# A change to a kernel

A Trainium2 kernel in raw Bass for eight cores. Each change is traced through the code before it is run; then its result is given, and at the end why.

## The inputs

From the reference program:

~~~python
kernel_name = 'mk_seq_postln_d1_jaxref_4096_8fc910'
def setup_inputs(seed: int = 0):
    np.random.seed(seed)
    _w = jnp.asarray
    def _L0_attn_setup():
        import jax, jax.numpy as jnp
        import numpy as np
        import math
        D_MODEL = 2048
        D_STATE = 16
        EXPAND = 2
        D_INNER = D_MODEL * EXPAND
        DT_RANK = math.ceil(D_MODEL / 16)
        BATCH, SEQ_LEN = (2, 512)
        key = jax.random.key(seed)
        ks = jax.random.split(key, 6)
        x = jax.random.normal(ks[0], (BATCH, SEQ_LEN, D_INNER), dtype=jnp.float32)
        A_log = jnp.log(jax.random.uniform(ks[1], (D_INNER, D_STATE), minval=0.5, maxval=16.0, dtype=jnp.float32))
        D = jnp.ones((D_INNER,), dtype=jnp.float32)
        x_proj_w = 0.02 * jax.random.normal(ks[2], (DT_RANK + 2 * D_STATE, D_INNER), dtype=jnp.float32)
        dt_init_std = DT_RANK ** (-0.5)
        dt_proj_w = jax.random.uniform(ks[3], (D_INNER, DT_RANK), minval=-dt_init_std, maxval=dt_init_std, dtype=jnp.float32)
        dt = jnp.exp(jax.random.uniform(ks[4], (D_INNER,), dtype=jnp.float32) * (math.log(0.1) - math.log(0.001)) + math.log(0.001))
        dt = jnp.clip(dt, 0.0001, None)
        dt_proj_b = dt + jnp.log(-jnp.expm1(-dt))
        return {'x': x, 'A_log': A_log, 'D': D, 'x_proj_w': x_proj_w, 'dt_proj_w': dt_proj_w, 'dt_proj_b': dt_proj_b}
    _L0_attn_in = _L0_attn_setup()
    def _L0_ffn_setup():
        import jax, jax.numpy as jnp
        import numpy as np
        QMAX = 127.0
        key = jax.random.key(seed)
        k1, k2 = jax.random.split(key)
        input_act = jax.random.normal(k1, (4, 2048, 4096), dtype=jnp.float32)
        weight = jax.random.normal(k2, (4096, 4096), dtype=jnp.float32) * 0.02
        return {'input_act': input_act, 'weight': weight}
    _L0_ffn_in = _L0_ffn_setup()
    _d = {
        "L0_attn_x": _L0_attn_in["x"],
        "L0_attn_A_log": _L0_attn_in["A_log"],
        "L0_attn_D": _L0_attn_in["D"],
        "L0_attn_x_proj_w": _L0_attn_in["x_proj_w"],
        "L0_attn_dt_proj_w": _L0_attn_in["dt_proj_w"],
        "L0_attn_dt_proj_b": _L0_attn_in["dt_proj_b"],
        "L0_ffn_weight": _L0_ffn_in["weight"],
    }
    _x0 = _d["L0_attn_x"]
    _d["L0_attn_x"] = jax.random.normal(jax.random.fold_in(jax.random.key(seed), 1), (4, 2048, 4096), dtype=_x0.dtype)
    del _x0
    return _d
~~~

## The kernel

This version passes the check below. Parts that the changes do not touch are left out, as marked.

~~~python
from contextlib import ExitStack
import numpy as np
import concourse.bass as bass
import concourse.mybir as mybir
from concourse.bass_utils import run_bass_kernel_spmd
F32 = mybir.dt.float32
BF16 = mybir.dt.bfloat16
F16 = mybir.dt.float16
AF = mybir.ActivationFunctionType
OP = mybir.AluOpType
AX = mybir.AxisListType
MAGIC = 1536.0
EPS = 1e-5
def _build(D, P, L, N, R):
    assert D == 4096 and P == 1024 and L == 1024 and N == 16 and R == 128
    T = P + L
    NT = D // 128
    G = NT * N
    NC8 = L // 128
    XP = R + 2 * N
    NB = D // 128
    NJ = D // 512
    nc = bass.Bass("TRN2", target_bir_lowering=False)
    def dram_in(name, shape, dt=F32):
        return nc.dram_tensor(name, shape, dt, kind="ExternalInput").ap()
    xT = dram_in("xT", [D, T])
# ... lines 27 to 34 left out
    identh_in = dram_in("identh", [128, 128], F16)
    identf_in = dram_in("identf", [128, 128])
    out_hbm = nc.dram_tensor("out", [L, D], F32, kind="ExternalOutput").ap()
    yT_hbm = nc.dram_tensor("yT_st", [L, D], BF16).ap()
    d_hbm = nc.dram_tensor("d_st", [L, D], F32).ap()
    r_hbm = nc.dram_tensor("r_st", [L, D], F32).ap()
    es = ExitStack()
    with es:
        def sem(name):
            return es.enter_context(nc.semaphore(name))
        l_small, l_xw, l_dw = sem("l_small"), sem("l_xw"), sem("l_dw")
        l_x = [sem(f"l_x{k}") for k in range(4)]
        l_w = [sem(f"l_w{k}") for k in range(5)]
        l_h = [sem(f"l_h{k}") for k in range(6)]
        l_u = sem("l_u")
        l_xt = [sem(f"l_xt{k}") for k in range(2)]
        l_yst = [sem(f"l_yst{k}") for k in range(2)]
        l_xe = [sem(f"l_xe{k}") for k in range(2)]
        l_ye = sem("l_ye")
# ... lines 54 to 57 left out
        l_rl = [sem(f"l_rl{k}") for k in range(4)]
        l_out = [sem(f"l_out{k}") for k in range(4)]
        p_xproj, p_bt = sem("p_xproj"), sem("p_bt")
        p_dtp, p_c, p_O, p_y = sem("p_dtp"), sem("p_c"), sem("p_O"), sem("p_y")
        p_T, p_F, p_w = sem("p_T"), sem("p_F"), sem("p_w")
        v_xw, v_xc, v_A, v_bc, v_dtin = sem("v_xw"), sem("v_xc"), sem("v_A"), sem("v_bc"), sem("v_dtin")
        v_BT, v_dg, v_dD = sem("v_BT"), sem("v_dg"), sem("v_dD")
        v_R, v_c, v_O = sem("v_R"), sem("v_c"), sem("v_O")
        v_z, v_nm, v_am, v_qs = sem("v_z"), sem("v_nm"), sem("v_am"), sem("v_qs")
        v_wam, v_wqs, v_ev = sem("v_wam"), sem("v_wqs"), sem("v_ev")
        v_tiny = sem("v_tiny")
# ... lines 69 to 71 left out
        a_exp, a_ln = sem("a_exp"), sem("a_ln")
        a_E, a_dA, a_y = sem("a_E"), sem("a_dA"), sem("a_y")
        a_ssq, a_rs, a_q = sem("a_ssq"), sem("a_rs"), sem("a_q")
        a_wr = sem("a_wr")
        a_wq, a_ev, a_sq, a_fr = sem("a_wq"), sem("a_ev"), sem("a_sq"), sem("a_fr")
        g_dw, g_up, g_uo, g_x, g_w = sem("g_dw"), sem("g_up"), sem("g_uo"), sem("g_x"), sem("g_w")
        g_d, g_eps = sem("g_d"), sem("g_eps")
        def sb(stack, name, cols, dt=F32, parts=128):
            return stack.enter_context(nc.sbuf_tensor(name, [parts, cols], dt))
        def pst(stack, name, cols, dt=F32):
            return stack.enter_context(nc.psum_tensor(name, [128, cols], dt))
        identb = sb(es, "identb_sb", 128, BF16)
# ... lines 84 to 115 left out
        ps_bc = pst(esX, "ps_bc", T)
        esX.close()
        esD = ExitStack()
        bcS = sb(esD, "bcS", T, BF16, 32)
        BT = sb(esD, "BT", 2 * NC8 * 32, BF16)
        diagB = sb(esD, "diagB", N * NC8 * 128, BF16)
        diagC = sb(esD, "diagC", N * NC8 * 128, BF16)
        ones = sb(esD, "ones", P, BF16)
        xt = [sb(esD, f"xt{k}", T) for k in range(2)]
        ebuf = sb(esD, "ebuf", 1024)
        dts = [sb(esD, f"dts{k}", T) for k in range(3)]
        tot = [sb(esD, f"tot{k}", 1) for k in range(2)]
        up = [sb(esD, f"up{k}", P, BF16) for k in range(2)]
        uo = sb(esD, "uo", L, BF16)
        uT = [sb(esD, f"uT{k}", L, BF16) for k in range(2)]
        x16 = [sb(esD, f"x16{k}", L, BF16) for k in range(2)]
        dD = [sb(esD, f"dD{k}", 128, BF16) for k in range(2)]
        Er = [sb(esD, f"Er{k}", P, BF16) for k in range(3)]
        wr = [sb(esD, f"wr{k}", P, BF16) for k in range(5)]
        wT = [sb(esD, f"wT{k}", P, BF16) for k in range(5)]
        dAr = [sb(esD, f"dAr{k}", L, BF16) for k in range(3)]
        hr = [sb(esD, f"hr{k}", L, BF16) for k in range(6)]
        hT = [sb(esD, f"hT{k}", L, BF16) for k in range(6)]
        carry = sb(esD, "carry", 2 * N)
        yT16 = [sb(esD, f"yT16{k}", L, BF16) for k in range(2)]
        ps_O = [pst(esD, f"ps_O{k}", L) for k in range(2)]
        ps_y = pst(esD, "ps_y", L)
        ps_dt = pst(esD, "ps_dt", 512)
        ps_c = pst(esD, "ps_c", 512)
# ... lines 145 to 161 left out
        rl = [Wn[k][:] for k in range(2)]
        rl += [slab[0][:, k * 2 * D : (k + 1) * 2 * D].bitcast(F32) for k in range(2)]
        PL = N + 5
        y_at, c_at = {}, {}
        for p in range(PL - 3, G):
            c_at.setdefault(p - PL + 3 + (p % N == 0), []).append(p)
        for k in range(G):
            y_at.setdefault(k - k % N + max(k % N + 3, 5 + (k % N) // 2), []).append(k)
        def sE(tt):
            return 2 * tt if tt < 4 else tt + 4
        def sW(b):
            return 2 * b + 1 if b < 4 else b + 8
        def kE(tt, grp):
            return 4 * sE(tt) + grp
        def kW(b, grp):
            return 4 * sW(b) + grp
        blk = es.enter_context(nc.Block())
        @blk.sync
        def _(sp):
# ... lines 181 to 187 left out
            for i in range(NT):
                k = i % 4
                if i >= 4:
                    if i % 2 == 0:
                        sp.wait_ge(v_xc, (i - 4) // 2 + 1)
                    else:
                        sp.wait_ge(a_xc, (i - 4) // 2 + 1)
                sp.dma_start(out=xld[k][:], in_=xT[i * 128 : (i + 1) * 128, :]).then_inc(l_x[k], 16)
                if i == 3:
                    sp.dma_start(out=dwf[:], in_=dtw_in[:]).then_inc(l_dw, 16)
            sp.wait_ge(p_xproj, NT)
            sp.wait_ge(g_dw, 1)
            for i in range(2):
                sp.dma_start(out=xt[i][:], in_=xT[i * 128 : (i + 1) * 128, :]).then_inc(l_xt[i], 16)
            def by_piece(t):
                return t[:].rearrange("p (c d) -> p c d", d=128)
            def turn_u(i):
                sp.wait_ge(g_uo, i + 1)
                if i >= 2:
                    sp.wait_ge(p_O, N * (i - 1))
                sp.dma_start(out=by_piece(uT[i % 2]), in_=uo[:], transpose=True).then_inc(l_u, 16)
            def turn_w(p):
                sp.wait_ge(g_w, p + 1)
                if p >= 5:
                    sp.wait_ge(p_c, p - 4)
                sp.dma_start(out=by_piece(wT[p % 5]), in_=wr[p % 5][:], transpose=True).then_inc(l_w[p % 5], 16)
            def turn_h(g):
                sp.wait_ge(v_O, g + 1)
                if g >= 6:
                    sp.wait_ge(p_y, g - 5)
                sp.dma_start(out=by_piece(hT[g % 6]), in_=hr[g % 6][:], transpose=True).then_inc(l_h[g % 6], 16)
            def store_y(i):
                sp.wait_ge(a_y, i + 1)
                sp.dma_start(
                    out=bass.AP(yT_hbm.tensor, i * 128, [[D, 128], [128 * D, NC8], [1, 128]]),
                    in_=yT16[i % 2][:],
                ).then_inc(l_yst[i % 2], 16)
            turn_u(0)
            for p in range(PL):
                turn_w(p)
            sp.wait_ge(g_x, 1)
            sp.dma_start(out=xt[0][:], in_=xT[2 * 128 : 3 * 128, :]).then_inc(l_xt[0], 16)
            for g in range(G):
                i, n = divmod(g, N)
                if g + PL < G:
                    turn_w(g + PL)
                turn_h(g)
                if n == 6 and i >= 1:
                    store_y(i - 1)
                if n == 8 and i + 1 < NT:
                    turn_u(i + 1)
                if n == 9 and i + 3 < NT:
                    sp.wait_ge(g_x, i + 2)
                    sp.dma_start(out=xt[(i + 3) % 2][:],
                                 in_=xT[(i + 3) * 128 : (i + 4) * 128, :]).then_inc(l_xt[(i + 3) % 2], 16)
            store_y(NT - 1)
            sp.wait_ge(a_y, NT)
            def load_x(tt):
                if tt >= 2:
                    sp.wait_ge(l_dst[tt % 2], 16 * (tt // 2))
                    sp.wait_ge(a_q, tt - 1)
                sp.dma_start(out=xe[tt % 2], in_=x_own[tt * 128 : (tt + 1) * 128, :]).then_inc(l_xe[tt % 2], 16)
            def load_y(tt):
                if tt >= 1:
                    sp.wait_ge(v_z, tt)
                sp.dma_start(out=ye[:], in_=yT_hbm[tt * 128 : (tt + 1) * 128, :]).then_inc(l_ye, 16)
# ... lines 254 to 281 left out
        def _(pe):
# ... lines 283 to 302 left out
            def dt_proj(i, c):
                if i == 0 and c == 0:
                    pe.wait_ge(v_dtin, 1)
                    pe.wait_ge(a_dtin, 1)
                    pe.wait_ge(g_dw, 1)
                if 4 * i + c > 0:
                    pe.wait_ge(a_exp, 4 * i + c)
                pe.matmul(ps_dt[:], dtw16[:, i * 128 : (i + 1) * 128], dtin[:, c * 512 : (c + 1) * 512],
                          start=True, stop=True).then_inc(p_dtp, 1)
            def last_state(p):
                i, n = divmod(p, N)
                if p == 0:
                    pe.wait_ge(v_BT, 1)
                if n == 0 and i >= 1:
                    pe.wait_ge(v_c, i)
                pe.wait_ge(l_w[p % 5], 16 * (p // 5 + 1))
                o = (i % 2) * N + n
                for c in range(NC8):
                    mm = pe.matmul(ps_c[:, o : o + 1], wT[p % 5][:, c * 128 : (c + 1) * 128],
                                   BT[:, c * 32 + n : c * 32 + n + 1], start=(c == 0), stop=(c == NC8 - 1))
                mm.then_inc(p_c, 1)
            def scan_input(g):
                i, n = divmod(g, N)
                if n == 0:
                    pe.wait_ge(l_u, 16 * (i + 1))
                if i == 0:
                    pe.wait_ge(v_dg, 2 * n + 1)
                if g >= 2:
                    pe.wait_ge(v_O, g - 1)
                for c in range(NC8):
                    o = (n * NC8 + c) * 128
                    mm = pe.matmul(ps_O[g % 2][:, c * 128 : (c + 1) * 128], uT[i % 2][:, c * 128 : (c + 1) * 128],
                                   diagB[:, o : o + 128], start=True, stop=True)
                mm.then_inc(p_O, 1)
            def sum_states(g):
                i, n = divmod(g, N)
                if n == 0:
                    if i >= 1:
                        pe.wait_ge(a_y, i)
                    pe.wait_ge(g_x, i + 1)
                    pe.wait_ge(v_dD, i + 1)
                    for c in range(NC8):
                        pe.matmul(ps_y[:, c * 128 : (c + 1) * 128], x16[i % 2][:, c * 128 : (c + 1) * 128],
                                  dD[i % 2][:], start=(c % 4 == 0), stop=False)
                if i == 0:
                    pe.wait_ge(v_dg, 2 * n + 2)
                pe.wait_ge(l_h[g % 6], 16 * (g // 6 + 1))
                for c in range(NC8):
                    o = (n * NC8 + c) * 128
                    mm = pe.matmul(ps_y[:, c * 128 : (c + 1) * 128], diagC[:, o : o + 128],
                                   hT[g % 6][:, c * 128 : (c + 1) * 128], start=False,
                                   stop=(n == N - 1 and c % 4 == 3))
                mm.then_inc(p_y, 1)
            for c in range(4):
                dt_proj(0, c)
            for c in range(4):
                dt_proj(1, c)
            for p in range(PL - 3):
                last_state(p)
            scan_input(0)
            for g in range(G + 3):
                i, n = divmod(g, N)
                if g + 1 < G:
                    scan_input(g + 1)
                for p in c_at.get(g, []):
                    last_state(p)
                for k in y_at.get(g, []):
                    sum_states(k)
                if i + 2 < NT and n in (0, 1, 4, 5):
                    dt_proj(i + 2, (0, 1, 4, 5).index(n))
            pe.wait_ge(a_y, NT)
            def free_T(k):
                if k >= 2:
                    if k % 2 == 0:
                        pe.wait_ge(v_ev, k // 2)
                    else:
                        pe.wait_ge(a_ev, k // 2)
# ... lines 380 to 449 left out
        def _(act):
# ... lines 451 to 461 left out
            def exp_dt(i, c):
                act.wait_ge(p_dtp, 4 * i + c + 1)
                if c % 2 == 0 and 2 * i + c // 2 > 0:
                    act.wait_ge(a_ln, 2 * i + c // 2)
                act.activation(ebuf[:, (c % 2) * 512 : (c % 2 + 1) * 512], ps_dt[:], AF.Exp,
                               bias=dtb[:, i : i + 1]).then_inc(a_exp, 1)
            def ln_dt(i, half):
                act.wait_ge(a_exp, 4 * i + 2 * half + 2)
                if half == 0:
                    if i >= 2:
                        act.wait_ge(v_R, i - 1)
                    if i >= 3:
                        act.wait_ge(a_E, N * (i - 2))
                    act.activation(dts[i % 3][:, 0:P], ebuf[:], AF.Ln, bias=1.0,
                                   accum_out=tot[i % 2][:]).then_inc(a_ln, 1)
                else:
                    if i >= 3:
                        act.wait_ge(a_dA, N * (i - 2))
                        act.wait_ge(g_uo, i - 2)
                    act.activation(dts[i % 3][:, P:T], ebuf[:], AF.Ln, bias=1.0).then_inc(a_ln, 1)
            def prepare(i):
                exp_dt(i, 0)
                exp_dt(i, 1)
                ln_dt(i, 0)
                exp_dt(i, 2)
                exp_dt(i, 3)
                ln_dt(i, 1)
            def decay_prefix(p):
                i, n = divmod(p, N)
                if n == 0:
                    act.wait_ge(v_R, i + 1)
                if p >= 3:
                    act.wait_ge(g_w, p - 2)
                act.activation(Er[p % 3][:], dts[i % 3][:, 0:P], AF.Exp,
                               scale=A_sb[:, p : p + 1]).then_inc(a_E, 1)
            def decay_own(g):
                i, n = divmod(g, N)
                if n == 0:
                    act.wait_ge(a_ln, 2 * i + 2)
                if g >= 3:
                    act.wait_ge(v_O, g - 2)
                act.activation(dAr[g % 3][:], dts[i % 3][:, P:T], AF.Exp,
                               scale=A_sb[:, g : g + 1]).then_inc(a_dA, 1)
            def evac_y(i):
                act.wait_ge(p_y, N * (i + 1))
                if i >= 2:
                    act.wait_ge(l_yst[i % 2], 16 * (i // 2))
                act.activation(yT16[i % 2][:], ps_y[:], AF.Copy).then_inc(a_y, 1)
            act.wait_ge(v_dtin, 1)
            act.wait_ge(g_dw, 1)
            act.wait_ge(v_A, 1)
# ... lines 513 to 547 left out
            def quant_x(tt):
                act.wait_ge(v_qs, tt + 1)
                act.activation(qb[sE(tt) % 2][:], xe[tt % 2], AF.Copy, scale=dqs[:, tt : tt + 1],
                               bias=MAGIC).then_inc(a_q, 1)
# ... lines 552 to 561 left out
            def evac_q(tt, grp):
                k = kE(tt, grp)
                act.wait_ge(p_T, k + 1)
                dst = bass.AP(xqT, grp * 8 * L + tt * 128, [[NT * L, 128], [L, 8], [1, 128]])
                act.activation(dst, ps_T[k % 2][:].rearrange("p (a b) -> p a b", b=128), AF.Copy,
                               bias=-MAGIC).then_inc(a_ev, 1)
# ... lines 568 to 576 left out
            def scale_rows(jg):
                act.wait_ge(p_w, jg + 1)
                if jg >= 2:
                    act.wait_ge(v_fo, NC8 * (jg - 1))
                act.activation(wscR[jg % 2][:], ps_W[:], AF.Copy).then_inc(a_wr, 1)
# ... lines 582 to 588 left out
            def final_scale(tt):
                f = tt * 8
                act.wait_ge(v_var, tt + 1)
                act.activation(fst[:, f + 4 : f + 5], fst[:, f + 3 : f + 4], AF.Ln, bias=eps_sb[:]).then_inc(a_fr, 1)
                act.wait_ge(a_fr, 2 * tt + 1)
                act.activation(fst[:, f + 5 : f + 6], fst[:, f + 4 : f + 5], AF.Exp, scale=-0.5).then_inc(a_fr, 1)
            def store_out(tt):
                act.wait_ge(v_n, tt + 1)
                act.dma_start(out=out_hbm[tt * 128 : (tt + 1) * 128, :], in_=rl[tt % 4]).then_inc(l_out[tt % 4], 16)
# ... lines 598 to 641 left out
        def _(v):
            tiny = [0]
            def step(ins):
                ins.then_inc(v_tiny, 1)
                tiny[0] += 1
                v.wait_ge(v_tiny, tiny[0])
# ... lines 648 to 656 left out
            v.wait_ge(p_xproj, NT)
            v.wait_ge(g_dw, 1)
            v.wait_ge(a_A, 1)
            v.tensor_copy(bcS[:], ps_bc[0:32, :]).then_inc(v_bc, 1)
            v.tensor_copy(dtin[:, 1024:T], ps_dtin[:, 1024:T]).then_inc(v_dtin, 1)
            v.wait_ge(p_bt, 1)
            v.memset(ones[:], 1.0)
            v.tensor_copy(BT[:], ps_c[:].bitcast(BF16)[:, 0:512]).then_inc(v_BT, 1)
            def reverse_sum(i):
                v.wait_ge(a_ln, 2 * i + 1)
                v.wait_ge(g_up, i + 1)
                nc.vector.tensor_tensor_scan(dts[i % 3][:, 0:P], ones[:], dts[i % 3][:, 0:P], tot[i % 2][:],
                                             OP.mult, OP.subtract).then_inc(v_R, 1)
            def diagonals(n):
                eye = bass.AP(identb, 0, [[128, 128], [0, NC8], [1, 128]])
                for k, dst in ((n, diagB), (N + n, diagC)):
                    col = bass.AP(BT, NC8 * 32 + k, [[2 * NC8 * 32, 128], [32, NC8], [0, 128]])
                    v.tensor_tensor(dst[:, n * L : (n + 1) * L].rearrange("p (c t) -> p c t", t=128), eye, col,
                                    OP.mult).then_inc(v_dg, 1)
            def diag_D(i):
                if i >= 2:
                    v.wait_ge(p_y, N * (i - 2) + 1)
                v.tensor_scalar_mul(dD[i % 2][:], identb[:], dvec[:, i : i + 1]).then_inc(v_dD, 1)
            def take_carry(i):
                v.wait_ge(p_c, N * (i + 1))
                if i >= 2:
                    v.wait_ge(v_O, N * (i - 1))
                o = (i % 2) * N
                v.tensor_copy(carry[:, o : o + N], ps_c[:, o : o + N]).then_inc(v_c, 1)
            def scan(g):
                i, n = divmod(g, N)
                v.wait_ge(a_dA, g + 1)
                v.wait_ge(p_O, g + 1)
                if g >= 6:
                    v.wait_ge(l_h[g % 6], 16 * (g // 6))
                if n == 0:
                    v.wait_ge(v_c, i + 1)
                o = g % (2 * N)
                nc.vector.tensor_tensor_scan(hr[g % 6][:], dAr[g % 3][:], ps_O[g % 2][:], carry[:, o : o + 1],
                                             OP.mult, OP.add).then_inc(v_O, 1)
            v.wait_ge(v_BT, 1)
            reverse_sum(0)
            for n in range(12):
                diagonals(n)
            reverse_sum(1)
            for n in range(12, N):
                diagonals(n)
            diag_D(0)
            take_carry(0)
            for g in range(G):
                i, n = divmod(g, N)
                scan(g)
                if n == 8 and i + 2 < NT:
                    reverse_sum(i + 2)
                if n == 10 and i + 1 < NT:
# ... lines 712 to 728 left out
            def act_scale(tt):
                v.wait_ge(a_rs, 2 * tt + 2)
                nc.vector.scalar_tensor_tensor(asc[:, tt : tt + 1], damax[:, tt : tt + 1], 1.0 / 127.0,
                                               drstd[:, tt : tt + 1], OP.mult, OP.mult).then_inc(v_asc, 1)
# ... lines 733 to 740 left out
            def evac_q(tt, grp):
                k = kE(tt, grp)
                v.wait_ge(p_T, k + 1)
                dst = bass.AP(xqT, grp * 8 * L + tt * 128, [[NT * L, 128], [L, 8], [1, 128]])
                v.tensor_scalar_add(dst, ps_T[k % 2][:].rearrange("p (a b) -> p a b", b=128),
                                    -MAGIC).then_inc(v_ev, 1)
# ... lines 747 to 842 left out
        def _(g_):
            g_.memset(eps_sb[:], EPS).then_inc(g_eps, 1)
            g_.wait_ge(l_dw, 16)
            g_.tensor_copy(dtw16[:], dwf[:]).then_inc(g_dw, 1)
            def prefix_u(i):
                g_.wait_ge(a_ln, 2 * i + 1)
                g_.wait_ge(l_xt[i % 2], 16 * (i // 2 + 1))
                if i >= 2:
                    g_.wait_ge(g_w, N * (i - 1))
                g_.tensor_tensor(up[i % 2][:], dts[i % 3][:, 0:P], xt[i % 2][:, 0:P], OP.mult).then_inc(g_up, 1)
            def own_u(i):
                g_.wait_ge(a_ln, 2 * i + 2)
                if i >= 1:
                    g_.wait_ge(l_u, 16 * i)
                g_.tensor_tensor(uo[:], dts[i % 3][:, P:T], xt[i % 2][:, P:T], OP.mult).then_inc(g_uo, 1)
            def cast_x(i):
                if i >= 2:
                    g_.wait_ge(p_y, N * (i - 2) + 1)
                g_.tensor_copy(x16[i % 2][:], xt[i % 2][:, P:T]).then_inc(g_x, 1)
            def weigh(p):
                i, n = divmod(p, N)
                g_.wait_ge(a_E, p + 1)
                if n == 0:
                    g_.wait_ge(g_up, i + 1)
                if p >= 5:
                    g_.wait_ge(l_w[p % 5], 16 * (p // 5))
                g_.tensor_tensor(wr[p % 5][:], Er[p % 3][:], up[i % 2][:], OP.mult).then_inc(g_w, 1)
            prefix_u(0)
            own_u(0)
            for p in range(5):
                weigh(p)
            prefix_u(1)
            cast_x(0)
            for p in range(5, PL):
                weigh(p)
            for g in range(G):
                i, n = divmod(g, N)
                if g + PL < G:
                    weigh(g + PL)
                if n == 4 and i + 2 < NT:
                    prefix_u(i + 2)
# ... lines 884 to 887 left out
            def centre(tt):
                g_.wait_ge(v_nm, tt + 1)
                g_.tensor_scalar(xe[tt % 2], xe[tt % 2], 1.0, nmean[:, tt : tt + 1], OP.mult, OP.add).then_inc(g_d, 1)
                g_.wait_ge(g_d, tt + 1)
                g_.dma_start(out=d_hbm[tt * 128 : (tt + 1) * 128, :], in_=xe[tt % 2]).then_inc(l_dst[tt % 2], 16)
# ... lines 893 to 903 left out
            def store_r(q):
                jg, tt = divmod(q, NC8)
                g_.wait_ge(v_r, q + 1)
                g_.dma_start(out=bass.AP(r_hbm.tensor, tt * 128 * D + jg * 512, [[D, 128], [1, 512]]),
                             in_=dch[q % 4][:]).then_inc(l_rst[q % 4], 16)
# ... lines 909 to 923 left out
_NC_CACHE = {}
def kernel(L0_attn_x, L0_attn_A_log, L0_attn_D, L0_attn_x_proj_w,
# ... lines 926 to 928 left out
    B, Tfull, Dm = x.shape
    A_log = np.asarray(L0_attn_A_log, np.float32)
    N = A_log.shape[1]
    R = np.asarray(L0_attn_dt_proj_w).shape[1]
    P = Tfull // 2
    L = Tfull // 2
    NT = Dm // 128
# ... lines 936 to 939 left out
    def by_tile(a):
        a = np.asarray(a, np.float32).reshape(NT, 128, -1)
        return np.ascontiguousarray(a.transpose(1, 0, 2).reshape(128, -1))
# ... lines 943 to 948 left out
    identb = np.eye(128, dtype=np.float32).astype(ml_dtypes.bfloat16)
# ... lines 950 to 954 left out
        xT = np.zeros((Dm, P + L), np.float32)
# ... lines 956 to 970 left out
~~~

## The check

Each version is built for the chip and then run in the instruction-level simulator with its race detector on. The run must end, and the outputs must be finite and agree with the reference within bounds. A version can fail by a data race, a semaphore race, a deadlock, NaN or inf, wrong values, a read of memory that it has not written, or a refusal by the build. The simulator fills memory that was never written with NaN and refuses most reads of bytes that still belong to an earlier tile.

## Change 1, to the kernel above

~~~diff
--- before.py
+++ after.py
@@ -35,6 +35,7 @@
     identh_in = dram_in("identh", [128, 128], F16)
     identf_in = dram_in("identf", [128, 128])
     out_hbm = nc.dram_tensor("out", [L, D], F32, kind="ExternalOutput").ap()
+    c_hbm = nc.dram_tensor("c_st", [3, L], BF16).ap()
     yT_hbm = nc.dram_tensor("yT_st", [L, D], BF16).ap()
     d_hbm = nc.dram_tensor("d_st", [L, D], F32).ap()
     r_hbm = nc.dram_tensor("r_st", [L, D], F32).ap()
@@ -46,8 +47,9 @@
         l_x = [sem(f"l_x{k}") for k in range(4)]
         l_w = [sem(f"l_w{k}") for k in range(5)]
         l_h = [sem(f"l_h{k}") for k in range(6)]
-        l_u = sem("l_u")
-        l_xt = [sem(f"l_xt{k}") for k in range(2)]
+        l_u, l_up = sem("l_u"), sem("l_up")
+        l_cst, l_C = sem("l_cst"), sem("l_C")
+        l_xp, l_xo = sem("l_xp"), sem("l_xo")
         l_yst = [sem(f"l_yst{k}") for k in range(2)]
         l_xe = [sem(f"l_xe{k}") for k in range(2)]
         l_ye = sem("l_ye")
@@ -58,11 +60,11 @@
         l_rl = [sem(f"l_rl{k}") for k in range(4)]
         l_out = [sem(f"l_out{k}") for k in range(4)]
         p_xproj, p_bt = sem("p_xproj"), sem("p_bt")
-        p_dtp, p_c, p_O, p_y = sem("p_dtp"), sem("p_c"), sem("p_O"), sem("p_y")
+        p_dtp, p_c, p_P, p_O, p_y = sem("p_dtp"), sem("p_c"), sem("p_P"), sem("p_O"), sem("p_y")
         p_T, p_F, p_w = sem("p_T"), sem("p_F"), sem("p_w")
         v_xw, v_xc, v_A, v_bc, v_dtin = sem("v_xw"), sem("v_xc"), sem("v_A"), sem("v_bc"), sem("v_dtin")
         v_BT, v_dg, v_dD = sem("v_BT"), sem("v_dg"), sem("v_dD")
-        v_R, v_c, v_O = sem("v_R"), sem("v_c"), sem("v_O")
+        v_R, v_c, v_P, v_O, v_w = sem("v_R"), sem("v_c"), sem("v_P"), sem("v_O"), sem("v_w")
         v_z, v_nm, v_am, v_qs = sem("v_z"), sem("v_nm"), sem("v_am"), sem("v_qs")
         v_wam, v_wqs, v_ev = sem("v_wam"), sem("v_wqs"), sem("v_ev")
         v_tiny = sem("v_tiny")
@@ -75,6 +77,7 @@
         a_wr = sem("a_wr")
         a_wq, a_ev, a_sq, a_fr = sem("a_wq"), sem("a_ev"), sem("a_sq"), sem("a_fr")
         g_dw, g_up, g_uo, g_x, g_w = sem("g_dw"), sem("g_up"), sem("g_uo"), sem("g_x"), sem("g_w")
+        g_c = sem("g_c")
         g_d, g_eps = sem("g_d"), sem("g_eps")
         def sb(stack, name, cols, dt=F32, parts=128):
             return stack.enter_context(nc.sbuf_tensor(name, [parts, cols], dt))
@@ -116,29 +119,35 @@
         ps_bc = pst(esX, "ps_bc", T)
         esX.close()
         esD = ExitStack()
-        bcS = sb(esD, "bcS", T, BF16, 32)
         BT = sb(esD, "BT", 2 * NC8 * 32, BF16)
         diagB = sb(esD, "diagB", N * NC8 * 128, BF16)
         diagC = sb(esD, "diagC", N * NC8 * 128, BF16)
         ones = sb(esD, "ones", P, BF16)
-        xt = [sb(esD, f"xt{k}", T) for k in range(2)]
+        xp, xo = sb(esD, "xp", P), sb(esD, "xo", L)
         ebuf = sb(esD, "ebuf", 1024)
-        dts = [sb(esD, f"dts{k}", T) for k in range(3)]
+        dtp = [sb(esD, f"dtp{k}", P) for k in range(2)]
+        dto = [sb(esD, f"dto{k}", L) for k in range(3)]
         tot = [sb(esD, f"tot{k}", 1) for k in range(2)]
         up = [sb(esD, f"up{k}", P, BF16) for k in range(2)]
+        upT = [sb(esD, f"upT{k}", P, BF16) for k in range(2)]
         uo = sb(esD, "uo", L, BF16)
+        Crep = sb(esD, "Crep", 3 * L, BF16)
+        gz = [sb(esD, f"gz{k}", L, BF16) for k in range(2)]
         uT = [sb(esD, f"uT{k}", L, BF16) for k in range(2)]
         x16 = [sb(esD, f"x16{k}", L, BF16) for k in range(2)]
         dD = [sb(esD, f"dD{k}", 128, BF16) for k in range(2)]
-        Er = [sb(esD, f"Er{k}", P, BF16) for k in range(3)]
+        Er = [sb(esD, f"Er{k}", P, BF16) for k in range(4)]
         wr = [sb(esD, f"wr{k}", P, BF16) for k in range(5)]
         wT = [sb(esD, f"wT{k}", P, BF16) for k in range(5)]
         dAr = [sb(esD, f"dAr{k}", L, BF16) for k in range(3)]
         hr = [sb(esD, f"hr{k}", L, BF16) for k in range(6)]
         hT = [sb(esD, f"hT{k}", L, BF16) for k in range(6)]
         carry = sb(esD, "carry", 2 * N)
-        yT16 = [sb(esD, f"yT16{k}", L, BF16) for k in range(2)]
-        ps_O = [pst(esD, f"ps_O{k}", L) for k in range(2)]
+        carryZ = sb(esD, "carryZ", 2 * 3)
+        yTs = sb(esD, "yTs", 2 * L, BF16)
+        yT16 = [yTs[:, k * L : (k + 1) * L] for k in range(2)]
+        bcS = yTs[0:32, :]
+        ps_I = [pst(esD, f"ps_I{k}", L) for k in range(2)]
         ps_y = pst(esD, "ps_y", L)
         ps_dt = pst(esD, "ps_dt", 512)
         ps_c = pst(esD, "ps_c", 512)
@@ -162,9 +171,31 @@
         rl = [Wn[k][:] for k in range(2)]
         rl += [slab[0][:, k * 2 * D : (k + 1) * 2 * D].bitcast(F32) for k in range(2)]
         PL = N + 5
+        ZN = (4, 9, 14)
+        def is_z(k):
+            return k % N in ZN
+        def nz(k):
+            return 3 * (k // N) + sum(1 for z in ZN if z < k % N)
+        def nx(k):
+            return k - nz(k)
+        turned, n_h = [0] * 6, []
+        for k in range(G):
+            turned[k % 6] += not is_z(k)
+            n_h.append(turned[k % 6])
+        items, slot_items = [("P", p) for p in range(PL) if is_z(p)], {}
+        for k in range(G):
+            here = ([("P", k + PL)] if k + PL < G and is_z(k + PL) else []) + [("O", k)]
+            slot_items[k] = here
+            items += here
+        place = {it: k for k, it in enumerate(items)}
+        diag_order = [("P", z) for z in ZN]
+        for k in range(N):
+            diag_order += [("B", k)] if k in ZN else [("B", k), ("C", k)]
+        diag_at = {it: k for k, it in enumerate(diag_order)}
         y_at, c_at = {}, {}
         for p in range(PL - 3, G):
-            c_at.setdefault(p - PL + 3 + (p % N == 0), []).append(p)
+            if not is_z(p):
+                c_at.setdefault(p - PL + 3 + (p % N == 0), []).append(p)
         for k in range(G):
             y_at.setdefault(k - k % N + max(k % N + 3, 5 + (k % N) // 2), []).append(k)
         def sE(tt):
@@ -195,10 +226,23 @@
                 sp.dma_start(out=xld[k][:], in_=xT[i * 128 : (i + 1) * 128, :]).then_inc(l_x[k], 16)
                 if i == 3:
                     sp.dma_start(out=dwf[:], in_=dtw_in[:]).then_inc(l_dw, 16)
+            sp.wait_ge(v_bc, 1)
+            for k, z in enumerate(ZN):
+                sp.dma_start(out=c_hbm[k : k + 1, :], in_=bcS[N + z : N + z + 1, P:T]).then_inc(l_cst, 16)
             sp.wait_ge(p_xproj, NT)
             sp.wait_ge(g_dw, 1)
-            for i in range(2):
-                sp.dma_start(out=xt[i][:], in_=xT[i * 128 : (i + 1) * 128, :]).then_inc(l_xt[i], 16)
+            def load_xp(i):
+                if i >= 1:
+                    sp.wait_ge(g_up, i)
+                sp.dma_start(out=xp[:], in_=xT[i * 128 : (i + 1) * 128, 0:P]).then_inc(l_xp, 16)
+            def load_xo(i):
+                if i >= 1:
+                    sp.wait_ge(g_x, i)
+                sp.dma_start(out=xo[:], in_=xT[i * 128 : (i + 1) * 128, P:T]).then_inc(l_xo, 16)
+            load_xp(0)
+            load_xo(0)
+            sp.wait_ge(l_cst, 48)
+            sp.dma_start(out=Crep[:], in_=bass.AP(c_hbm.tensor, 0, [[0, 128], [1, 3 * L]])).then_inc(l_C, 16)
             def by_piece(t):
                 return t[:].rearrange("p (c d) -> p c d", d=128)
             def turn_u(i):
@@ -206,11 +250,20 @@
                 if i >= 2:
                     sp.wait_ge(p_O, N * (i - 1))
                 sp.dma_start(out=by_piece(uT[i % 2]), in_=uo[:], transpose=True).then_inc(l_u, 16)
+            def turn_up(i):
+                sp.wait_ge(g_up, i + 1)
+                if i >= 2:
+                    sp.wait_ge(p_P, 3 * (i - 1))
+                sp.dma_start(out=by_piece(upT[i % 2]), in_=up[i % 2][:], transpose=True).then_inc(l_up, 16)
             def turn_w(p):
-                sp.wait_ge(g_w, p + 1)
-                if p >= 5:
-                    sp.wait_ge(p_c, p - 4)
-                sp.dma_start(out=by_piece(wT[p % 5]), in_=wr[p % 5][:], transpose=True).then_inc(l_w[p % 5], 16)
+                k = nx(p)
+                if p < PL:
+                    sp.wait_ge(v_w, k + 1)
+                else:
+                    sp.wait_ge(g_w, k + 1 - nx(PL))
+                if k >= 5:
+                    sp.wait_ge(p_c, k - 4)
+                sp.dma_start(out=by_piece(wT[k % 5]), in_=wr[k % 5][:], transpose=True).then_inc(l_w[k % 5], 16)
             def turn_h(g):
                 sp.wait_ge(v_O, g + 1)
                 if g >= 6:
@@ -220,26 +273,34 @@
                 sp.wait_ge(a_y, i + 1)
                 sp.dma_start(
                     out=bass.AP(yT_hbm.tensor, i * 128, [[D, 128], [128 * D, NC8], [1, 128]]),
-                    in_=yT16[i % 2][:],
+                    in_=yT16[i % 2],
                 ).then_inc(l_yst[i % 2], 16)
+            load_xp(1)
+            turn_up(0)
             turn_u(0)
             for p in range(PL):
-                turn_w(p)
-            sp.wait_ge(g_x, 1)
-            sp.dma_start(out=xt[0][:], in_=xT[2 * 128 : 3 * 128, :]).then_inc(l_xt[0], 16)
+                if not is_z(p):
+                    turn_w(p)
+                if p == 8:
+                    turn_up(1)
+            load_xp(2)
+            load_xo(1)
             for g in range(G):
                 i, n = divmod(g, N)
-                if g + PL < G:
+                if g + PL < G and not is_z(g + PL):
                     turn_w(g + PL)
-                turn_h(g)
+                if not is_z(g):
+                    turn_h(g)
+                if n == 7 and i + 2 < NT:
+                    turn_up(i + 2)
                 if n == 6 and i >= 1:
                     store_y(i - 1)
                 if n == 8 and i + 1 < NT:
                     turn_u(i + 1)
-                if n == 9 and i + 3 < NT:
-                    sp.wait_ge(g_x, i + 2)
-                    sp.dma_start(out=xt[(i + 3) % 2][:],
-                                 in_=xT[(i + 3) * 128 : (i + 4) * 128, :]).then_inc(l_xt[(i + 3) % 2], 16)
+                if n == 6 and i + 3 < NT:
+                    load_xp(i + 3)
+                if n == 9 and i + 2 < NT:
+                    load_xo(i + 2)
             store_y(NT - 1)
             sp.wait_ge(a_y, NT)
             def load_x(tt):
@@ -315,25 +376,51 @@
                     pe.wait_ge(v_BT, 1)
                 if n == 0 and i >= 1:
                     pe.wait_ge(v_c, i)
-                pe.wait_ge(l_w[p % 5], 16 * (p // 5 + 1))
+                k = nx(p)
+                pe.wait_ge(l_w[k % 5], 16 * (k // 5 + 1))
                 o = (i % 2) * N + n
                 for c in range(NC8):
-                    mm = pe.matmul(ps_c[:, o : o + 1], wT[p % 5][:, c * 128 : (c + 1) * 128],
+                    mm = pe.matmul(ps_c[:, o : o + 1], wT[k % 5][:, c * 128 : (c + 1) * 128],
                                    BT[:, c * 32 + n : c * 32 + n + 1], start=(c == 0), stop=(c == NC8 - 1))
                 mm.then_inc(p_c, 1)
+            def free_I(it):
+                k = place[it]
+                if k >= 2:
+                    kind, b = items[k - 2]
+                    if kind == "P":
+                        pe.wait_ge(v_P, nz(b) + 1)
+                    else:
+                        pe.wait_ge(v_O, b + 1)
+                return ps_I[k % 2]
+            def prefix_input(p):
+                i, n = divmod(p, N)
+                pe.wait_ge(l_up, 16 * (i + 1))
+                if i == 0:
+                    pe.wait_ge(v_dg, diag_at[("P", n)] + 1)
+                ps = free_I(("P", p))
+                for c in range(NC8):
+                    o = (n * NC8 + c) * 128
+                    mm = pe.matmul(ps[:, c * 128 : (c + 1) * 128], upT[i % 2][:, c * 128 : (c + 1) * 128],
+                                   diagC[:, o : o + 128], start=True, stop=True)
+                mm.then_inc(p_P, 1)
             def scan_input(g):
                 i, n = divmod(g, N)
                 if n == 0:
                     pe.wait_ge(l_u, 16 * (i + 1))
                 if i == 0:
-                    pe.wait_ge(v_dg, 2 * n + 1)
-                if g >= 2:
-                    pe.wait_ge(v_O, g - 1)
+                    pe.wait_ge(v_dg, diag_at[("B", n)] + 1)
+                ps = free_I(("O", g))
                 for c in range(NC8):
                     o = (n * NC8 + c) * 128
-                    mm = pe.matmul(ps_O[g % 2][:, c * 128 : (c + 1) * 128], uT[i % 2][:, c * 128 : (c + 1) * 128],
+                    mm = pe.matmul(ps[:, c * 128 : (c + 1) * 128], uT[i % 2][:, c * 128 : (c + 1) * 128],
                                    diagB[:, o : o + 128], start=True, stop=True)
                 mm.then_inc(p_O, 1)
+            def fill(it):
+                kind, k = it
+                if kind == "P":
+                    prefix_input(k)
+                else:
+                    scan_input(k)
             def sum_states(g):
                 i, n = divmod(g, N)
                 if n == 0:
@@ -344,26 +431,41 @@
                     for c in range(NC8):
                         pe.matmul(ps_y[:, c * 128 : (c + 1) * 128], x16[i % 2][:, c * 128 : (c + 1) * 128],
                                   dD[i % 2][:], start=(c % 4 == 0), stop=False)
-                if i == 0:
-                    pe.wait_ge(v_dg, 2 * n + 2)
-                pe.wait_ge(l_h[g % 6], 16 * (g // 6 + 1))
-                for c in range(NC8):
-                    o = (n * NC8 + c) * 128
-                    mm = pe.matmul(ps_y[:, c * 128 : (c + 1) * 128], diagC[:, o : o + 128],
-                                   hT[g % 6][:, c * 128 : (c + 1) * 128], start=False,
-                                   stop=(n == N - 1 and c % 4 == 3))
-                mm.then_inc(p_y, 1)
+                if is_z(g):
+                    pe.wait_ge(g_c, nz(g) + 1)
+                    for c in range(NC8):
+                        mm = pe.matmul(ps_y[:, c * 128 : (c + 1) * 128], gz[nz(g) % 2][:, c * 128 : (c + 1) * 128],
+                                       identb[:], start=False, stop=(n == N - 1 and c % 4 == 3))
+                    mm.then_inc(p_y, 1)
+                else:
+                    if i == 0:
+                        pe.wait_ge(v_dg, diag_at[("C", n)] + 1)
+                    pe.wait_ge(l_h[g % 6], 16 * n_h[g])
+                    for c in range(NC8):
+                        o = (n * NC8 + c) * 128
+                        mm = pe.matmul(ps_y[:, c * 128 : (c + 1) * 128], diagC[:, o : o + 128],
+                                       hT[g % 6][:, c * 128 : (c + 1) * 128], start=False,
+                                       stop=(n == N - 1 and c % 4 == 3))
+                    mm.then_inc(p_y, 1)
             for c in range(4):
                 dt_proj(0, c)
             for c in range(4):
                 dt_proj(1, c)
+            ahead = items[: place[("O", 0)] + 1]
+            fill(ahead[0])
+            fill(ahead[1])
+            ahead = ahead[2:]
             for p in range(PL - 3):
-                last_state(p)
-            scan_input(0)
+                if is_z(p):
+                    fill(ahead.pop(0))
+                else:
+                    last_state(p)
+            for it in ahead:
+                fill(it)
             for g in range(G + 3):
                 i, n = divmod(g, N)
-                if g + 1 < G:
-                    scan_input(g + 1)
+                for it in slot_items.get(g + 1, []):
+                    fill(it)
                 for p in c_at.get(g, []):
                     last_state(p)
                 for k in y_at.get(g, []):
@@ -470,15 +572,15 @@
                 if half == 0:
                     if i >= 2:
                         act.wait_ge(v_R, i - 1)
-                    if i >= 3:
-                        act.wait_ge(a_E, N * (i - 2))
-                    act.activation(dts[i % 3][:, 0:P], ebuf[:], AF.Ln, bias=1.0,
+                    if i >= 2:
+                        act.wait_ge(a_E, N * (i - 1))
+                    act.activation(dtp[i % 2][:], ebuf[:], AF.Ln, bias=1.0,
                                    accum_out=tot[i % 2][:]).then_inc(a_ln, 1)
                 else:
                     if i >= 3:
                         act.wait_ge(a_dA, N * (i - 2))
                         act.wait_ge(g_uo, i - 2)
-                    act.activation(dts[i % 3][:, P:T], ebuf[:], AF.Ln, bias=1.0).then_inc(a_ln, 1)
+                    act.activation(dto[i % 3][:], ebuf[:], AF.Ln, bias=1.0).then_inc(a_ln, 1)
             def prepare(i):
                 exp_dt(i, 0)
                 exp_dt(i, 1)
@@ -490,9 +592,15 @@
                 i, n = divmod(p, N)
                 if n == 0:
                     act.wait_ge(v_R, i + 1)
-                if p >= 3:
-                    act.wait_ge(g_w, p - 2)
-                act.activation(Er[p % 3][:], dts[i % 3][:, 0:P], AF.Exp,
+                if p >= 4:
+                    b = p - 4
+                    if is_z(b):
+                        act.wait_ge(v_P, nz(b) + 1)
+                    elif b < PL:
+                        act.wait_ge(v_w, nx(b) + 1)
+                    else:
+                        act.wait_ge(g_w, nx(b) + 1 - nx(PL))
+                act.activation(Er[p % 4][:], dtp[i % 2][:], AF.Exp,
                                scale=A_sb[:, p : p + 1]).then_inc(a_E, 1)
             def decay_own(g):
                 i, n = divmod(g, N)
@@ -500,13 +608,13 @@
                     act.wait_ge(a_ln, 2 * i + 2)
                 if g >= 3:
                     act.wait_ge(v_O, g - 2)
-                act.activation(dAr[g % 3][:], dts[i % 3][:, P:T], AF.Exp,
+                act.activation(dAr[g % 3][:], dto[i % 3][:], AF.Exp,
                                scale=A_sb[:, g : g + 1]).then_inc(a_dA, 1)
             def evac_y(i):
                 act.wait_ge(p_y, N * (i + 1))
                 if i >= 2:
                     act.wait_ge(l_yst[i % 2], 16 * (i // 2))
-                act.activation(yT16[i % 2][:], ps_y[:], AF.Copy).then_inc(a_y, 1)
+                act.activation(yT16[i % 2], ps_y[:], AF.Copy).then_inc(a_y, 1)
             act.wait_ge(v_dtin, 1)
             act.wait_ge(g_dw, 1)
             act.wait_ge(v_A, 1)
@@ -657,7 +765,7 @@
             v.wait_ge(p_xproj, NT)
             v.wait_ge(g_dw, 1)
             v.wait_ge(a_A, 1)
-            v.tensor_copy(bcS[:], ps_bc[0:32, :]).then_inc(v_bc, 1)
+            v.tensor_copy(bcS, ps_bc[0:32, :]).then_inc(v_bc, 1)
             v.tensor_copy(dtin[:, 1024:T], ps_dtin[:, 1024:T]).then_inc(v_dtin, 1)
             v.wait_ge(p_bt, 1)
             v.memset(ones[:], 1.0)
@@ -665,20 +773,40 @@
             def reverse_sum(i):
                 v.wait_ge(a_ln, 2 * i + 1)
                 v.wait_ge(g_up, i + 1)
-                nc.vector.tensor_tensor_scan(dts[i % 3][:, 0:P], ones[:], dts[i % 3][:, 0:P], tot[i % 2][:],
+                nc.vector.tensor_tensor_scan(dtp[i % 2][:], ones[:], dtp[i % 2][:], tot[i % 2][:],
                                              OP.mult, OP.subtract).then_inc(v_R, 1)
-            def diagonals(n):
+            def diagonals(it):
+                kind, n = it
+                k = n if kind == "P" else NC8 * 32 + n if kind == "B" else NC8 * 32 + N + n
+                dst = diagB if kind == "B" else diagC
                 eye = bass.AP(identb, 0, [[128, 128], [0, NC8], [1, 128]])
-                for k, dst in ((n, diagB), (N + n, diagC)):
-                    col = bass.AP(BT, NC8 * 32 + k, [[2 * NC8 * 32, 128], [32, NC8], [0, 128]])
-                    v.tensor_tensor(dst[:, n * L : (n + 1) * L].rearrange("p (c t) -> p c t", t=128), eye, col,
-                                    OP.mult).then_inc(v_dg, 1)
+                col = bass.AP(BT, k, [[2 * NC8 * 32, 128], [32, NC8], [0, 128]])
+                v.tensor_tensor(dst[:, n * L : (n + 1) * L].rearrange("p (c t) -> p c t", t=128), eye, col,
+                                OP.mult).then_inc(v_dg, 1)
+            def weigh_first(p):
+                i, n = divmod(p, N)
+                k = nx(p)
+                v.wait_ge(a_E, p + 1)
+                if n == 0:
+                    v.wait_ge(g_up, i + 1)
+                if k >= 5:
+                    v.wait_ge(l_w[k % 5], 16 * (k // 5))
+                v.tensor_tensor(wr[k % 5][:], Er[p % 4][:], up[i % 2][:], OP.mult).then_inc(v_w, 1)
+            def last_state_z(p):
+                i, n = divmod(p, N)
+                o = (i % 2) * 3 + ZN.index(n)
+                v.wait_ge(a_E, p + 1)
+                v.wait_ge(p_P, nz(p) + 1)
+                if i >= 2:
+                    v.wait_ge(v_O, N * (i - 1))
+                nc.vector.scalar_tensor_tensor(Er[p % 4][:], Er[p % 4][:], 1.0, ps_I[place[("P", p)] % 2][:],
+                                               OP.mult, OP.mult, accum_out=carryZ[:, o : o + 1]).then_inc(v_P, 1)
             def diag_D(i):
                 if i >= 2:
                     v.wait_ge(p_y, N * (i - 2) + 1)
                 v.tensor_scalar_mul(dD[i % 2][:], identb[:], dvec[:, i : i + 1]).then_inc(v_dD, 1)
             def take_carry(i):
-                v.wait_ge(p_c, N * (i + 1))
+                v.wait_ge(p_c, nx(N * (i + 1)))
                 if i >= 2:
                     v.wait_ge(v_O, N * (i - 1))
                 o = (i % 2) * N
@@ -688,23 +816,42 @@
                 v.wait_ge(a_dA, g + 1)
                 v.wait_ge(p_O, g + 1)
                 if g >= 6:
-                    v.wait_ge(l_h[g % 6], 16 * (g // 6))
-                if n == 0:
-                    v.wait_ge(v_c, i + 1)
-                o = g % (2 * N)
-                nc.vector.tensor_tensor_scan(hr[g % 6][:], dAr[g % 3][:], ps_O[g % 2][:], carry[:, o : o + 1],
+                    if is_z(g - 6):
+                        v.wait_ge(g_c, nz(g - 6) + 1)
+                    else:
+                        v.wait_ge(l_h[g % 6], 16 * n_h[g - 6])
+                if is_z(g):
+                    v.wait_ge(v_P, nz(g) + 1)
+                    o = (i % 2) * 3 + ZN.index(n)
+                    first = carryZ[:, o : o + 1]
+                else:
+                    if n == 0:
+                        v.wait_ge(v_c, i + 1)
+                    o = g % (2 * N)
+                    first = carry[:, o : o + 1]
+                nc.vector.tensor_tensor_scan(hr[g % 6][:], dAr[g % 3][:], ps_I[place[("O", g)] % 2][:], first,
                                              OP.mult, OP.add).then_inc(v_O, 1)
             v.wait_ge(v_BT, 1)
+            for it in diag_order[:3]:
+                diagonals(it)
             reverse_sum(0)
-            for n in range(12):
-                diagonals(n)
-            reverse_sum(1)
-            for n in range(12, N):
-                diagonals(n)
+            left = diag_order[3:]
+            for p in range(PL):
+                if is_z(p):
+                    last_state_z(p)
+                else:
+                    weigh_first(p)
+                if p == 11:
+                    reverse_sum(1)
+                diagonals(left.pop(0))
+            for it in left:
+                diagonals(it)
             diag_D(0)
             take_carry(0)
             for g in range(G):
                 i, n = divmod(g, N)
+                if g + PL < G and is_z(g + PL):
+                    last_state_z(g + PL)
                 scan(g)
                 if n == 8 and i + 2 < NT:
                     reverse_sum(i + 2)
@@ -846,38 +993,49 @@
             g_.tensor_copy(dtw16[:], dwf[:]).then_inc(g_dw, 1)
             def prefix_u(i):
                 g_.wait_ge(a_ln, 2 * i + 1)
-                g_.wait_ge(l_xt[i % 2], 16 * (i // 2 + 1))
+                g_.wait_ge(l_xp, 16 * (i + 1))
                 if i >= 2:
-                    g_.wait_ge(g_w, N * (i - 1))
-                g_.tensor_tensor(up[i % 2][:], dts[i % 3][:, 0:P], xt[i % 2][:, 0:P], OP.mult).then_inc(g_up, 1)
+                    g_.wait_ge(l_up, 16 * (i - 1))
+                    g_.wait_ge(v_w, min(nx(N * (i - 1)), nx(PL)))
+                    if i >= 3:
+                        g_.wait_ge(g_w, nx(N * (i - 1)) - nx(PL))
+                g_.tensor_tensor(up[i % 2][:], dtp[i % 2][:], xp[:], OP.mult).then_inc(g_up, 1)
             def own_u(i):
                 g_.wait_ge(a_ln, 2 * i + 2)
+                g_.wait_ge(l_xo, 16 * (i + 1))
                 if i >= 1:
                     g_.wait_ge(l_u, 16 * i)
-                g_.tensor_tensor(uo[:], dts[i % 3][:, P:T], xt[i % 2][:, P:T], OP.mult).then_inc(g_uo, 1)
+                g_.tensor_tensor(uo[:], dto[i % 3][:], xo[:], OP.mult).then_inc(g_uo, 1)
             def cast_x(i):
                 if i >= 2:
                     g_.wait_ge(p_y, N * (i - 2) + 1)
-                g_.tensor_copy(x16[i % 2][:], xt[i % 2][:, P:T]).then_inc(g_x, 1)
+                g_.tensor_copy(x16[i % 2][:], xo[:]).then_inc(g_x, 1)
             def weigh(p):
                 i, n = divmod(p, N)
+                k = nx(p)
                 g_.wait_ge(a_E, p + 1)
                 if n == 0:
                     g_.wait_ge(g_up, i + 1)
-                if p >= 5:
-                    g_.wait_ge(l_w[p % 5], 16 * (p // 5))
-                g_.tensor_tensor(wr[p % 5][:], Er[p % 3][:], up[i % 2][:], OP.mult).then_inc(g_w, 1)
+                g_.wait_ge(l_w[k % 5], 16 * (k // 5))
+                g_.tensor_tensor(wr[k % 5][:], Er[p % 4][:], up[i % 2][:], OP.mult).then_inc(g_w, 1)
+            def times_C(g):
+                z = nz(g)
+                if z == 0:
+                    g_.wait_ge(l_C, 16)
+                if z >= 2:
+                    g_.wait_ge(p_y, (z - 2) // 3 * N + ZN[(z - 2) % 3] + 1)
+                g_.wait_ge(v_O, g + 1)
+                o = (z % 3) * L
+                g_.tensor_tensor(gz[z % 2][:], hr[g % 6][:], Crep[:, o : o + L], OP.mult).then_inc(g_c, 1)
             prefix_u(0)
             own_u(0)
-            for p in range(5):
-                weigh(p)
             prefix_u(1)
             cast_x(0)
-            for p in range(5, PL):
-                weigh(p)
             for g in range(G):
                 i, n = divmod(g, N)
-                if g + PL < G:
+                if g >= 1 and is_z(g - 1):
+                    times_C(g - 1)
+                if g + PL < G and not is_z(g + PL):
                     weigh(g + PL)
                 if n == 4 and i + 2 < NT:
                     prefix_u(i + 2)
~~~

### Trace

1. Hunks in order.
- DRAM `c_hbm` [3, 1024] bf16 is added.
- Semaphores: `l_xt` goes; `l_up`, `l_cst`, `l_C`, `l_xp`, `l_xo`, `p_P`, `v_P`, `v_w`, `g_c` come.
- SBUF: `xt` becomes `xp`/`xo`, and `dts` becomes `dtp`(2)/`dto`(3). `Er` goes from 3 to 4 slots. `upT`, `Crep`, `gz`, `carryZ` are new, and `bcS` becomes a view of `yTs`. `ps_O` is renamed `ps_I`.
- Tables: `ZN=(4,9,14)`, `nz`, `nx`, `n_h`, `items`, `place`, `diag_order`.
- SP: C rows go out and back in broadcast, plus `load_xp`, `load_xo`, `turn_up`, and compacted `turn_w`.
- PE: `prefix_input`, `free_I`, `fill`, and a z branch in `sum_states`.
- ACT: new waits for `dtp` and `Er`.
- DVE: `weigh_first`, `last_state_z`, reordered diagonals.
- Pool: `times_C`, with the first weighing moved to DVE.

2. Space. Per partition: `bcS` -4096, x buffers -8192, dt buffers -4096, `upT` +4096, `Crep` +6144, `gz` +4096, `Er` +2048, `carryZ` +24 before padding. The net is about +24 bytes, so no full sum is needed. PSUM keeps 4+2+1+1 = 8 banks.

3. Does `bcS` inside `yTs` lose data? `yTs` has 2048 columns = T. DVE writes rows 0..31; the SP store waits `v_bc`. The first overwrite is `evac_y(0)`, after `p_y` 16. That follows `g_c`, then `l_C` 16, then the SP wait `l_cst` 48. The PE transposes come earlier in PE order. The three stores share `l_cst`, but only the full 48 is waited on. Closed.

4. Is the z arithmetic right? `("P", n)` puts B of the prefix (BT column n) into diagC slot n, unused by C for a z state. The matmul `upT.T @ diag(B)` gives u[d,t]B[t] in PSUM. `last_state_z` multiplies by Er and accumulates into fp32 `carryZ`, which is the old sum of wr·B. Output: `gz` = h·C in [d,t], and with `identb` moving this gives [t,d], matching `diagC.T @ hT`. `Crep` offset (z%3)·L matches the row order of the stores. The only start in ps_y is on the x16 matmuls, and stop falls at n=15, not a z.

5. Operand legality. `scalar_tensor_tensor` has one PSUM input, fp32, and an SBUF bf16 input; the accumulator is fp32 SBUF. Pool's `times_C` touches SBUF only. The Trainium skill's PSUM page allows VectorE one PSUM tensor input, and this is one.

6. Does `take_carry` read unwritten PSUM? It still copies 16 columns, and z columns 4, 9, 14 get no `last_state`. The copy `ps_c[:].bitcast(BF16)[:, 0:512]` into BT shows that bytes 0..1023 were filled by the transposes, i.e. fp32 columns 0..255. `start=True` clears bits, not data, as the skill's PSUM page states. The stale pairs are finite bf16 values, and z scans use `carryZ`. Harmless.

7. Can `l_up` mix two DMAs? `turn_up(1)` follows `turn_w(8)`, k=7, which waits `p_c` 3. PE reaches `last_state(2)` only after `prefix_input(4)` saw `l_up` 16. `turn_up(2)` follows `turn_h(7)`, so scan 7 is done, after P20 saw 32. In general `v_O` 16i+8 implies the wait for 16(i+2). `l_xp` and `l_xo` reload only after `g_up`/`g_x`, whose producers waited for the earlier load. Closed by these chains.

8. Ring `ps_I`. Items begin P4, P9, P14, P20, O0. PE fills P4 and P9 first, then P14 at p=4 (waits `v_P` 1), P20 at p=9 (`v_P` 2, `l_up` 32), O0 at p=14 (`v_P` 3). Three pops meet three z values below 18. DVE consumes in that order: z before `scan(g)`. Parity is by `place`, so PE and DVE hold different banks.

9. Prologue deadlock? DVE does three P diagonals, `reverse_sum(0)`, then p=0..20. z4 needs `p_P` 1 and `a_E` 5; `decay_prefix(4)` needs `v_w` 1. `decay_prefix(8)` needs `v_P` 1, and PE must first finish `dt_proj(1,3)`, needing `a_exp` 7. The old chain also forced part of `prepare(1)` before that point: `decay_prefix(8)` waited `g_w` 6, behind `prefix_u(1)`, behind `a_ln` 3. The ACT call order itself is left out.

P20 needs `turn_up(1)`, behind `turn_w(8)` with `v_w` 8, all earlier. `last_state(16)` waits `v_c` 1, from `take_carry(0)` after DVE's p loop. That loop's last needs are k=16 (`l_w[1]` 48, turn k=11, `p_c` 7) and `p_P` 4, filled at p=9. `take_carry(0)` needs nx(16)=13, and PE has done 13 by p=15. No cycle.

10. Steady state, tile i. PE step n=3 fills P(16i+25) after scan 16i+2, and O(16i+4) after scan 16i+3. DVE's z25 needs `a_E` 16i+26. Step 4 fills O(16i+5) after that z. Step 14 fills P(16i+36), O(16i+15) after scan 16i+14, whose inputs need nothing later. PE's step 13, where `last_state(16i+31)` runs, has the same wait as before. `dt_proj` at step 4 now also waits on `decay_prefix(16i+25)`; whether ACT calls `exp_dt` before it is in left-out lines, so only the ordinary order can be assumed.

11. Ring reuse.
- `wr`: k>=5 waits `l_w[k%5]`; the first Pool weighing k=17 waits `l_w[2]` 48, i.e. k=2,7,12. nx(21)=17 matches `g_w` offsets.
- `up`: `prefix_u(3)` waits `l_up` 32, `v_w` 17, `g_w` 9, and nx(32)=26=17+9.
- `upT`: `p_P` 3(i-1). `Er`: p-4's consumer by kind.
- `dtp`: `a_E` N(i-1) covers tile i-2. `dto`: `a_dA` and `g_uo`.
- `hr`: z predecessor by `g_c`, others by 16·n_h[g-6]. `gz`: `p_y` of z-2.
- `carryZ`: `v_O` N(i-1).

12. Diagonals number 3+16+13=32; `left` is 29, 21 popped and 8 after. PE waits use `diag_at`+1, and the first need of C is after all are queued.

13. Loads: `load_xp` 0,1,2 then i+3; `load_xo` 0,1 then i+2. The SP wait at n=6 needs `prefix_u(i+2)`, Pool n=4. The n=9 wait is the old `g_x` i+2. The last `times_C` is Pool g=511 for state 510.

14. Partly left out are the first pool's contents, whose bytes `xp` may reuse, and ACT's main loop order. What is printed shows no fault. The riskiest new access is the shared `ps_I` ring between prefix products and scans, closed by `free_I`, whose wait follows the item two places back. The forecast is a pass, with a deadlock from ACT order as the remaining risk.

Verdict before the run: it passes the check (chance of passing: 77 in 100).

### Result

The version deadlocked.

~~~text
DeadlockException: Deadlock detected!
simulate(): machine quiescent with 5 timeline(s) still parked — deadlock:
  Core 0: DVE waits for an instruction of its own.
  Core 0: DVE is stuck at I-25365 (EventSemaphore, just before kernel.py:802): v_O (Sem170) is 15 and must be >= 16. DVE I-25370 (TensorScalarPtr, kernel.py:832) would add 1, but comes 5 instructions after this wait, on the same engine; 496 more instructions would add to it.
  Core 0: PE is stuck at I-3985 (EventSemaphore, just before kernel.py:415): v_P (Sem169) is 6 and must be >= 7. DVE I-25366 (TensorScalarPtr, kernel.py:802) would add 1, but comes 1 instruction after I-25365, where DVE is stuck; 89 more instructions would add to it.
  Core 0: PL is stuck at I-29105 (EventSemaphore, just before kernel.py:1020): a_E (Sem190) is 37 and must be >= 38. ACT I-21858 (Activation, kernel.py:603) would add 1, but comes 3 instructions after I-21855, where ACT is stuck; 474 more instructions would add to it.
  Core 0: ACT is stuck at I-21855 (EventSemaphore, just before kernel.py:611): v_O (Sem170) is 15 and must be >= 16. DVE I-25370 (TensorScalarPtr, kernel.py:832) would add 1, but comes 5 instructions after I-25365, where DVE is stuck; 496 more instructions would add to it.
  Core 0: SP is stuck at I-261 (EventSemaphore, just before kernel.py:271): v_O (Sem170) is 15 and must be >= 16. DVE I-25370 (TensorScalarPtr, kernel.py:832) would add 1, but comes 5 instructions after I-25365, where DVE is stuck; 496 more instructions would add to it.
~~~

## Trying a fix

DVE waits at line 802 for `v_O` 16, has 15, and its next scan comes behind that wait. The line is `v.wait_ge(v_O, N * (i - 1))` in `last_state_z`. The loop calls `last_state_z(g + PL)` before `scan(g)`. With PL = 21, g = 15 gives p = 36, i = 2, n = 4: fifteen scans are done, sixteen are asked. PE's missing `v_P` 7 is this call's own increment; ACT and SP need the sixteenth scan; Pool follows ACT. Trace step 11 accepted the count without this order. The slot `carryZ[:, o]` was last read by `scan(p - 2 * N)`, so only `v_O` p - 2N + 1 is owed: 5 at p = 36. Moving the call behind the scan would instead disturb the `ps_I` order. `take_carry` replaces all columns at once, so its count of whole tiles is right.

~~~diff
--- before.py
+++ after.py
@@ -799,5 +799,5 @@
                 v.wait_ge(p_P, nz(p) + 1)
                 if i >= 2:
-                    v.wait_ge(v_O, N * (i - 1))
+                    v.wait_ge(v_O, p - 2 * N + 1)
                 nc.vector.scalar_tensor_tensor(Er[p % 4][:], Er[p % 4][:], 1.0, ps_I[place[("P", p)] % 2][:],
                                                OP.mult, OP.mult, accum_out=carryZ[:, o : o + 1]).then_inc(v_P, 1)
~~~

At the call p - 21 scans have been issued and p - 31 are required, so the wait is always satisfiable and still orders the write of `carryZ` after its last reader. P36 was filled at PE step 14 and `a_E` stands at 37, so DVE proceeds and raises `v_P` to 7. No buffer changes. Later tiles, beyond the stop, may hide a race or an order fault in the left-out ACT loop; the printed counts repeat per tile. Chance of passing: 86 in 100.

The patched version passed the check.

The pass confirms that the lowered count frees DVE and that the later tiles order correctly in the simulator; the patched version was not run on a chip. It cures the fault and gives up nothing of the change. The try's "would instead disturb the `ps_I` order" overstates: only the consumption order shifts, `free_I` waits for each occupant by name, and `scan(15)` needs nothing of P36, so calling `last_state_z` behind `scan(g)` looks possible too, untested.

## Why change 1 failed

The rule that decides shows in the message: an engine runs its queue in order, so it cannot wait for an increment that stands later in that queue. Before the change DVE computed no last state. PE summed every last state into `ps_c`, and DVE's only write of scan start values was `take_carry`, one copy for a whole tile, for which a count of whole tiles is fitting.

A chip would hang too (not run): the Trainium skill gives VectorE a strict FIFO queue and names unsatisfiable semaphore waits as a cause of hangs.

The trace in hindsight. Step 11 went wrong. It closed "`carryZ`: `v_O` N(i-1)" by asking only whether the wait protects the slot, and assumed that it could be met. Step 10 came within a line of the fault: it named P(16i+36) at step 14 with "whose inputs need nothing later". That looked at PE's inputs, while DVE's own `v_O` wait was never counted at that place. Its sample, z25, has i = 1 and skips the `if i >= 2` wait.

Step 8 had already noted "z before `scan(g)`", which is the order that needed the count. The other z states have slack: p = 41 comes at g = 20, with 20 scans issued against 16 asked.

Step 14's "What is printed shows no fault" is false, since the wait and the loop that places it before `scan(g)` are both printed. It placed the remaining risk in ACT's order and called the `ps_I` ring the riskiest access. Neither causes this stop, and the patched version passes with both unchanged.

To carry over. When work for a later item is placed ahead of the current item on the same engine, compute each wait on that engine's own semaphore against the increments already issued there, at the first iteration where the wait is active and for every residue, here n = 4, 9 and 14. A wait that guards a slot correctly can still ask for more than the reuse needs.
